# A change to a kernel

A Trainium2 kernel in Tile for eight cores. Each change is traced through the code before it is run; then its result is given, and at the end why.

## The inputs

From the reference program:

~~~python
kernel_name = 'mk_flamingo_gated_d1_seqx_r8_376c1c'
~~~

The reference program's inputs, by name, type and shape, before any split over the cores:

~~~text
x: bfloat16 [4, 256, 256]
ctx_512: bfloat16 [4, 256, 64]
g_xattn: bfloat16 [1]
g_ffn: bfloat16 [1]
L0_xattn_Wq: bfloat16 [2048, 256]
L0_xattn_w_kc_q: bfloat16 [16, 128, 192]
L0_xattn_w_kc_kv: bfloat16 [16, 128, 64]
L0_xattn_W_qr: bfloat16 [16, 192, 64]
L0_xattn_W_kr: bfloat16 [16, 64, 64]
L0_xattn_Wo: bfloat16 [256, 2048]
L0_ffn_in_gamma: bfloat16 [256]
L0_ffn_in_beta: bfloat16 [256]
L0_ffn_agg_w: bfloat16 [256, 256]
L0_ffn_agg_b: bfloat16 [256]
L0_ffn_pn_gamma: bfloat16 [256]
L0_ffn_pn_beta: bfloat16 [256]
L0_ffn_d1_w: bfloat16 [256, 1024]
L0_ffn_d1_b: bfloat16 [1024]
L0_ffn_d2_w: bfloat16 [1024, 256]
L0_ffn_d2_b: bfloat16 [256]
L0_ffn_bc_w: bfloat16 [256, 256]
L0_ffn_bc_b: bfloat16 [256]
L0_ffn_gate_w: bfloat16 [256, 256]
L0_ffn_gate_b: bfloat16 [256]
L0_ffn_out_gamma: bfloat16 [256]
L0_ffn_out_beta: bfloat16 [256]
~~~

## The kernel

This version passes the check below.

~~~python
import numpy as np
import ml_dtypes
from concourse import mybir
import concourse.bass as bass
BF = mybir.dt.bfloat16
F32 = mybir.dt.float32
AF = mybir.ActivationFunctionType
AX = mybir.AxisListType
ALU = mybir.AluOpType
GRP = [list(range(8))]
def input_shard_spec():
    c8 = ("core_a", "core_b", "hbm")
    return {
        "x": (("core_a", "core_b"), "hbm", None),
        "L0_xattn_Wq": (c8, None),
        "L0_xattn_w_kc_q": (c8, None, None),
        "L0_xattn_w_kc_kv": (c8, None, None),
        "L0_xattn_W_qr": (c8, None, None),
        "L0_xattn_W_kr": (c8, None, None),
        "L0_xattn_Wo": (None, c8),
    }
def _consts():
    ident = np.eye(128, dtype=np.float32)
    inv = 1.0 / 10000.0 ** (np.arange(0, 64, 2, dtype=np.float32) / np.float32(64))
    fr = np.arange(256, dtype=np.float32)[:, None] * inv[None, :].astype(np.float32)
    sin = np.repeat(np.sin(fr), 2, axis=-1)
    cos = np.repeat(np.cos(fr), 2, axis=-1)
    sin[:, :32] *= -1.0
    big = np.concatenate([ident, cos.reshape(128, 128), sin.reshape(128, 128)], axis=1)
    return np.ascontiguousarray(big.astype(ml_dtypes.bfloat16))
def kernel(tc, ins, outs):
    nc = tc.nc
    V, S, P, T, Y = nc.vector, nc.scalar, nc.gpsimd, nc.tensor, nc.sync
    out = outs[0]
    ctab = nc.inline_tensor(_consts(), name="ctab")
    def nosync(later, earlier):
        tc.add_manual_dep(later.ins, earlier.ins.name,
                          mybir.DependencyInfo(mybir.DependencyClass.NoSync, mybir.DependencyReason.DATA),
                          reason="order")
    with tc.sbuf_pool(name="sb", bufs=1) as sb, tc.psum_pool(name="pw", bufs=4) as pw, \
            tc.psum_pool(name="px", bufs=2) as px, tc.psum_pool(name="pc", bufs=2) as pc:
        def t_(shape, dt, name):
            return sb.tile(shape, dt, name=name)
        xo = t_([128, 256], BF, "xo")
        cst = t_([128, 384], BF, "cst")
        wq = t_([128, 2, 256], BF, "wq")
        kcq = t_([128, 2, 192], BF, "kcq")
        wqr = t_([96, 2, 2, 64], BF, "wqr")
        wkr = t_([64, 2, 64], BF, "wkr")
        kv = t_([128, 8, 64], BF, "kv")
        wo = t_([128, 2, 256], BF, "wo")
        kckv = t_([128, 2, 64], BF, "kckv")
        vecs = t_([128, 256], BF, "vecs")
        gb = t_([128, 2], BF, "gb")
        aggw = t_([128, 2, 256], BF, "aggw")
        gatew = t_([128, 2, 256], BF, "gatew")
        bcw = t_([128, 2, 256], BF, "bcw")
        d1 = t_([128, 2, 1024], BF, "d1")
        d2 = t_([128, 8, 256], BF, "d2")
        w2 = lambda n: ins["L0_ffn_" + n].rearrange("(c p) f -> p c f", p=128)
        ident = cst[:, 0:128]
        cos = cst[:, 128:256].rearrange("p (c d) -> p c d", c=2)
        sin = cst[:, 256:384].rearrange("p (c d) -> p c d", c=2)
        mhalf = t_([128, 1], F32, "mhalf")
        onesb = t_([128, 128], BF, "onesb")
        kTd = t_([128, 1024], BF, "kTd")
        kTz = t_([128, 2, 1024], BF, "kTz")
        kvd = t_([128, 8, 130], BF, "kvd")
        wqrT = t_([128, 2, 96], BF, "wqrT")
        wkrT = t_([128, 2, 64], BF, "wkrT")
        qlz = t_([128, 4, 32], BF, "qlz")
        tt = t_([128, 2, 2], BF, "tt")
        eps0 = t_([128, 1], F32, "eps0")
        epsc = t_([128, 1], F32, "epsc")
        epsz = t_([128, 1], F32, "epsz")
        tg = t_([128, 2], F32, "tg")
        warm = t_([128, 4], F32, "warm")
        xlg = t_([128, 4], BF, "xlg")
        xag = t_([128, 256], BF, "xag")
        xlall = t_([128, 8, 4], BF, "xlall")
        xall = t_([128, 8, 256], BF, "xall")
        vall = t_([128, 8, 256], BF, "vall")
        plall = t_([128, 8, 2], F32, "plall")
        cxall = t_([128, 8, 128], BF, "cxall")
        fall = t_([128, 8, 256], BF, "fall")
        def rstd_of(var_ap, eps, name):
            ve = t_([128, 1], F32, name + "_ve")
            V.tensor_scalar_add(ve[:], var_ap, eps)
            r = t_([128, 1], F32, name + "_r")
            P.tensor_tensor(r[:], ve[:], mhalf[:], op=ALU.pow)
            return r
        ET = mybir.EngineType
        with tc.collective(replica_groups=GRP, sems=6,
                           shared_outs=[xlall[:], xall[:], vall[:], plall[:], cxall[:], fall[:]]) as cc, \
                tc.manual_schedule(engines={ET.PE, ET.Activation, ET.DVE, ET.Pool, ET.SP}):
            s_l, s_x, s_p, s_v, s_c, s_f = cc.sems
            Y.dma_start(out=xo[:], in_=ins["x"][0])
            S.dma_start(out=wq[:], in_=ins["L0_xattn_Wq"].rearrange("(h k) d -> k h d", k=128))
            Y.dma_start(out=cst[:], in_=ctab[:, :])
            S.dma_start(out=kcq[:], in_=ins["L0_xattn_w_kc_q"].rearrange("h k q -> k h q"))
            Y.dma_start(out=kv[:].rearrange("p (b c) d -> p b c d", c=2),
                        in_=ins["ctx_512"].rearrange("b (p c) d -> p b c d", c=2))
            for c, E_ in ((0, S), (1, Y)):
                E_.dma_start(out=wqr[:, c], in_=ins["L0_xattn_W_qr"][:, c * 96:(c + 1) * 96, :].rearrange("h q r -> q h r"))
            Y.dma_start(out=wkr[:], in_=ins["L0_xattn_W_kr"].rearrange("h d r -> d h r"))
            S.dma_start(out=wo[:], in_=ins["L0_xattn_Wo"].rearrange("(c p) k -> p c k", p=128))
            Y.dma_start(out=kckv[:], in_=ins["L0_xattn_w_kc_kv"].rearrange("h k d -> k h d"))
            S.dma_start(out=aggw[:], in_=w2("agg_w"))
            V.memset(mhalf[:], -0.5)
            V.memset(warm[:], 0.5)
            V.memset(kTz[0:64, 1, :], 0.0)
            V.memset(kTz[64:128, 0, :], 0.0)
            V.memset(onesb[:], 1.0)
            V.memset(kvd[:, :, 128:130], 1.0)
            V.memset(wkrT[:], 0.0)
            V.memset(qlz[:], 0.0)
            V.memset(tt[:], 1.0 / 256.0)
            V.memset(vecs[:], 0.0)
            V.memset(eps0[:], 1e-11 / (1.0 + 1e-6))
            V.memset(epsc[:], 1e-6)
            V.memset(epsz[:], 1e-6)
            S.activation(warm[:, 0:1], mhalf[:], AF.Tanh)
            Y.dma_start(out=gb[:, 0:1], in_=ins["g_xattn"].rearrange("(a b) -> a b", a=1).to_broadcast([128, 1]))
            Y.dma_start(out=gb[:, 1:2], in_=ins["g_ffn"].rearrange("(a b) -> a b", a=1).to_broadcast([128, 1]))
            for i, n in enumerate(["in_gamma", "in_beta", "agg_b", "pn_gamma", "pn_beta", "d2_b", "bc_b", "gate_b",
                                   "out_gamma", "out_beta"]):
                Y.dma_start(out=vecs[i:i + 1, :], in_=ins["L0_ffn_" + n].rearrange("(a b) -> a b", a=1))
            Y.dma_start(out=vecs[10:14, :], in_=ins["L0_ffn_d1_b"].rearrange("(a b) -> a b", a=4))
            Y.dma_start(out=gatew[:], in_=w2("gate_w"))
            Y.dma_start(out=bcw[:], in_=w2("bc_w"))
            st = t_([128, 6], F32, "st")
            V.bn_stats(st[:], xo[:])
            mv = t_([128, 2], F32, "mv")
            V.bn_aggr(mv[:], st[:])
            r0 = rstd_of(mv[:, 1:2], 1e-5, "ln0")
            pxl = px.tile([128, 4], F32, name="pxl", tag="x")
            for c in range(2):
                T.matmul(pxl[:, 2 + c:3 + c], xo[:, c * 128:(c + 1) * 128], ident[:, 127:128], start=True, stop=True)
            x0 = t_([128, 256], BF, "x0")
            V.tensor_scalar(x0[:], xo[:], mv[:, 0:1], r0[:, 0:1], op0=ALU.subtract, op1=ALU.mult)
            pa = [pw.tile([96, 2, 256], F32, name=f"pa{qc}", tag="w") for qc in range(2)]
            for qc in range(2):
                for h in range(2):
                    T.matmul(pa[qc][:, h, :], kcq[:, h, qc * 96:(qc + 1) * 96], wq[:, h, :], start=True, stop=True)
            for c in range(2):
                T.matmul(pxl[:, c:c + 1], x0[:, c * 128:(c + 1) * 128], ident[:, 127:128], start=True, stop=True)
            pxt = px.tile([128, 2, 128], BF, name="pxt", tag="x")
            for c in range(2):
                T.transpose(pxt[:, c, :], x0[:, c * 128:(c + 1) * 128], ident)
            V.tensor_copy(xlg[:], pxl[:])
            V.tensor_copy(xag[:], pxt[:].rearrange("p c f -> p (c f)"))
            n = cc.remote_dma_broadcast_einops(xlall[:], xlg[:], remote_sem=s_l, repeat="R p f -> S p R f")
            cc.wait_inc(s_l, n, acquire=[xlall[:]])
            n = cc.remote_dma_broadcast_einops(xall[:], xag[:], remote_sem=s_x, repeat="R p f -> S p R f")
            cc.wait_inc(s_x, n, acquire=[xall[:]])
            P.dma_start(out=d1[:], in_=w2("d1_w"))
            xv = xall[:].rearrange("p r (c f) -> p r c f", c=2)
            tcs = t_([128, 8, 64], BF, "tcs")
            tsn = t_([128, 8, 64], BF, "tsn")
            kv4 = kv[:].rearrange("p (b c) d -> p b c d", c=2)
            ts4 = tsn[:].rearrange("p (b c) d -> p b c d", c=2)
            bc4 = lambda a, lo, hi: a[:, :, lo:hi].unsqueeze(1).to_broadcast([128, 4, 2, hi - lo])
            V.tensor_mul(ts4[:, :, :, 0:32], kv4[:, :, :, 32:64], bc4(sin, 0, 32))
            V.tensor_mul(ts4[:, :, :, 32:64], kv4[:, :, :, 0:32], bc4(sin, 32, 64))
            pwr = px.tile([128, 2, 128], BF, name="pwr", tag="x")
            for c in range(2):
                T.transpose(pwr[:, c, 0:96], wqr[:, c].rearrange("q h r -> q (h r)"), ident[0:96, 0:96])
            pkr = px.tile([128, 64], BF, name="pkr", tag="x")
            T.transpose(pkr[:], wkr[:].rearrange("d h r -> d (h r)"), ident[0:64, 0:64])
            a1 = t_([96, 2, 2, 256], BF, "a1")
            for qc in range(2):
                S.copy(a1[:, qc], pa[qc][:])
            V.tensor_copy(wqrT[:], pwr[:, :, 0:96])
            for h in range(2):
                V.tensor_copy(wkrT[h * 64:(h + 1) * 64, h, :], pkr[h * 64:(h + 1) * 64, :])
            V.tensor_mul(tcs[:].rearrange("p (b c) d -> p b c d", c=2), kv4, bc4(cos, 0, 64))
            pw2 = px.tile([96, 2, 128], F32, name="pw2", tag="x")
            for qc in range(2):
                T.matmul(pw2[:, qc, :], wqrT[:, qc, :], wkrT[:].rearrange("p h d -> p (h d)"), start=True, stop=True)
            w2s = t_([96, 2, 128], BF, "w2s")
            S.copy(w2s[:], pw2[:])
            for i in range(2):
                V.tensor_add(kvd[:, :, i * 64:(i + 1) * 64], tcs[:], tsn[:])
            pq = px.tile([128, 2, 128], F32, name="pq", tag="x")
            for c in range(2):
                for h in range(2):
                    for qc in range(2):
                        T.matmul(pq[:, c, h * 64:(h + 1) * 64], a1[:, qc, h, c * 128:(c + 1) * 128],
                                 w2s[:, qc, h * 64:(h + 1) * 64], start=(qc == 0), stop=(qc == 1))
            qf = t_([128, 2, 128], BF, "qf")
            S.copy(qf[:], pq[:])
            pwt = pw.tile([128, 2, 2, 128], BF, name="pwt", tag="w")
            for h in range(2):
                for oc in range(2):
                    T.transpose(pwt[:, h, oc, :], wo[:, oc, h * 128:(h + 1) * 128], ident)
            woT = t_([128, 2, 256], BF, "woT")
            V.tensor_copy(woT[:], pwt[:].rearrange("p h o f -> p h (o f)"))
            pkt = pw.tile([128, 1024], BF, name="pkt", tag="w")
            for i in range(8):
                T.transpose(pkt[:, i * 128:(i + 1) * 128], kvd[:, i, 0:128], ident)
            pl_ = px.tile([128, 4], F32, name="pql", tag="x")
            for c in range(2):
                T.matmul(pl_[:], qf[:, c, :], xlall[:, 1:8:2, c], start=(c == 0), stop=(c == 1))
            V.tensor_copy(kTd[:], pkt[:])
            V.tensor_copy(qlz[0:64, :, 0:1], pl_[0:64, :].unsqueeze(2))
            V.tensor_copy(qlz[64:128, :, 1:2], pl_[64:128, :].unsqueeze(2))
            S.copy(kTz[0:64, 0, :], pkt[0:64, :])
            V.tensor_copy(kTz[64:128, 1, :], pkt[64:128, :])
            psl = px.tile([128, 256], F32, name="psl", tag="x")
            for b in range(4):
                T.matmul(psl[b * 32:(b + 1) * 32, :], qlz[:, b, :], kTd[:, b * 256:(b + 1) * 256], start=True, stop=True)
            qT = t_([128, 1024], BF, "qT")
            pqt = [pw.tile([128, 4, 128], F32, name=f"pqt{i}", tag="w") for i in range(2)]
            for n2 in range(2):
                for c in range(2):
                    T.matmul(pqt[n2][:], qf[:, c, :], xv[:, n2 * 4:(n2 + 1) * 4, c, :], start=(c == 0), stop=(c == 1))
            nml = t_([128, 1], F32, "nml")
            V.tensor_reduce(nml[:], psl[:], axis=AX.X, op=ALU.max, negate=True)
            el = t_([128, 256], BF, "el")
            S.activation(el[:], psl[:], AF.Exp, bias=nml[:, 0:1])
            V.tensor_copy(qT[:, 0:512], pqt[0][:].rearrange("p a b -> p (a b)"))
            S.activation(tg[:], gb[:], AF.Tanh)
            pv = px.tile([128, 256], F32, name="pv", tag="x")
            for h in range(2):
                T.matmul(pv[h * 64:(h + 1) * 64, :], kckv[:, h, :], woT[:, h, :], start=True, stop=True)
            pet = px.tile([128, 2, 128], BF, name="pet", tag="x")
            for k in range(2):
                T.transpose(pet[:, k, :], el[:, k * 128:(k + 1) * 128], ident)
            vf = t_([128, 256], BF, "vf")
            S.activation(vf[:], pv[:], AF.Copy, scale=tg[:, 0:1])
            elT = t_([128, 2, 2, 4], BF, "elT")
            V.tensor_copy(elT[:].rearrange("p k h b -> p k b h"),
                          pet[:].rearrange("p k (b j) -> p k b j", j=32)[:, :, :, 0:2])
            S.copy(qT[:, 512:1024], pqt[1][:].rearrange("p a b -> p (a b)"))
            E = t_([128, 8, 2, 256], BF, "E")
            nm = t_([128, 4, 2, 2], BF, "nm")
            exps = []
            def M(b, u):
                psc = pw.tile([128, 2, 256], F32, name="psc", tag="w")
                T.matmul(psc[:], qT[:, (2 * b + u) * 128:(2 * b + u + 1) * 128], kTz[:, :, b * 256:(b + 1) * 256],
                         start=True, stop=True)
                V.tensor_reduce(nm[:, b, u, :], psc[:], axis=AX.X, op=ALU.max, negate=True)
            def X(b, h):
                pst = pw.tile([128, 2, 256], F32, name="pst", tag="w")
                for k in range(2):
                    for u in range(2):
                        o = pst[:, k, u * 128:(u + 1) * 128]
                        T.matmul(o, kTz[:, h, b * 256 + k * 128:b * 256 + (k + 1) * 128],
                                 qT[:, (2 * b + u) * 128:(2 * b + u + 1) * 128], start=True, stop=False)
                        T.matmul(o, nm[:, b, u, h:h + 1].to_broadcast([128, 128]), ident, start=False, stop=True)
                exps.append(S.activation(E[:, 2 * b + h], pst[:], AF.Exp))
            cxn = t_([128, 8, 128], BF, "cxn")
            def N(b):
                pcx = px.tile([128, 2, 2, 65], F32, name="pcx", tag="x")
                for u in range(2):
                    for h in range(2):
                        for k in range(2):
                            T.matmul(pcx[:, u, h, :], E[:, 2 * b + h, k, u * 128:(u + 1) * 128], kvd[:, 2 * b + k, 64:129],
                                     start=(k == 0), stop=(k == 1))
                rb = t_([128, 2, 2, 1], F32, f"rb{b}")
                V.reciprocal(rb[:], pcx[:, :, :, 64:65])
                cn = t_([128, 2, 2, 64], BF, f"cn{b}")
                V.tensor_mul(cn[:], pcx[:, :, :, 0:64], rb[:].to_broadcast([128, 2, 2, 64]))
                pct = px.tile([128, 2, 128], BF, name="pct", tag="x")
                for u in range(2):
                    T.transpose(pct[:, u, :], cn[:, u].rearrange("p h d -> p (h d)"), ident)
                S.copy(cxn[:, 2 * b:2 * b + 2, :], pct[:])
            pcl = px.tile([128, 12], F32, name="pcl", tag="x")
            for k in range(2):
                T.matmul(pcl[:, 4:12], onesb[:], elT[:, k].rearrange("p h b -> p (h b)"), start=(k == 0), stop=(k == 1))
            for h in range(2):
                for b in range(4):
                    for k in range(2):
                        T.matmul(pcl[h * 64:(h + 1) * 64, b:b + 1], kvd[:, 2 * b + k, 0:64], elT[:, k, h, b:b + 1],
                                 start=(k == 0), stop=(k == 1))
            rl = t_([128, 4], F32, "rl")
            for h in range(2):
                V.reciprocal(rl[h * 64:(h + 1) * 64, :], pcl[h * 64:(h + 1) * 64, 4 + 4 * h:8 + 4 * h])
            xl8 = t_([128, 2, 4], F32, "xl8")
            V.tensor_scalar_mul(xl8[:], xlall[:, 1:8:2, 2:4].rearrange("p b c -> p c b"), 0.125)
            cl = t_([128, 4], BF, "cl")
            V.tensor_mul(cl[:], pcl[:, 0:4], rl[:])
            M(0, 0)
            ppl = px.tile([128, 2, 4], F32, name="ppl", tag="x")
            for c in range(2):
                T.matmul(ppl[:, c, :], vf[:, c * 128:(c + 1) * 128], cl[:], start=True, stop=True)
            pls = t_([128, 8, 2], F32, "pls")
            for u in range(2):
                V.tensor_add(pls[:].rearrange("p (b u) c -> p u c b", u=2)[:, u], ppl[:], xl8[:])
            n = cc.remote_dma_broadcast_einops(plall[:], pls[:], remote_sem=s_p, rearrange="R p S f -> S p R f")
            cc.wait_inc(s_p, n, acquire=[plall[:]])
            P.dma_start(out=d2[:], in_=w2("d2_w"))
            n = cc.remote_dma_broadcast_einops(vall[:], vf[:], remote_sem=s_v, repeat="R p f -> S p R f")
            cc.wait_inc(s_v, n, acquire=[vall[:]])
            M(0, 1)
            M(1, 0)
            X(0, 0)
            X(0, 1)
            pvc = px.tile([128, 2, 128], BF, name="pvc", tag="x")
            for c in range(2):
                T.transpose(pvc[:, c, :], vecs[:, c * 128:(c + 1) * 128], ident)
            vcb = t_([128, 2, 16], BF, "vcb")
            vcf = t_([128, 2, 16], F32, "vcf")
            V.tensor_copy(vcb[:], pvc[:, :, 0:16])
            V.tensor_copy(vcf[:], pvc[:, :, 0:16])
            g16 = t_([128, 2, 2], F32, "g16")
            V.tensor_scalar_mul(g16[:, 0, :], vcf[:, :, 0], float(16.0 / np.sqrt(1.0 + 1e-6)))
            V.tensor_scalar_mul(g16[:, 1, :], vcf[:, :, 3], 16.0)
            pca = px.tile([128, 2], F32, name="pca", tag="x")
            for i in range(2):
                for c in range(2):
                    T.matmul(pca[:, i:i + 1], aggw[:, c, i * 128:(i + 1) * 128], vcb[:, c, 1:2], start=(c == 0), stop=(c == 1))
            pc0 = px.tile([128, 8], F32, name="pc0", tag="x")
            for j in range(8):
                for c in range(2):
                    T.matmul(pc0[:, j:j + 1], d1[:, c, j * 128:(j + 1) * 128], vcb[:, c, 4:5], start=(c == 0), stop=(c == 1))
            ca = t_([128, 2], F32, "ca")
            V.tensor_add(ca[:], pca[:], vcf[:, :, 2])
            c0 = t_([128, 4, 2], F32, "c0")
            V.tensor_add(c0[:], pc0[:].rearrange("p (q c) -> p q c", c=2), vcf[:, :, 10:14].rearrange("p c q -> p q c"))
            def ln_stats(src, which, eps_t, name):
                ps = pc.tile([128, 2], F32, name="pss", tag="c")
                for c in range(2):
                    T.matmul(ps[:], tt[:, c, 0:1].to_broadcast([128, 128]), tt[:, c, :], start=(c == 0), stop=(c == 1))
                q = t_([128, 1], F32, name + "q")
                V.scalar_tensor_tensor(q[:], ps[:, 1:2], ps[:, 1:2], eps_t[:], op0=ALU.mult, op1=ALU.subtract)
                tcg = t_([128, 2], BF, name + "t")
                V.scalar_tensor_tensor(tcg[:], src, ps[:, 1:2], g16[:, which, :], op0=ALU.subtract, op1=ALU.mult)
                v = t_([128, 1], F32, name + "v")
                V.scalar_tensor_tensor(v[:], q[:], -256.0, ps[:, 0:1], op0=ALU.mult, op1=ALU.add)
                r = t_([128, 1], F32, name + "r")
                P.tensor_tensor(r[:], v[:], mhalf[:], op=ALU.pow)
                return r, tcg
            th = [t_([128, 2], F32, f"th{k}") for k in range(4)]
            step = {}
            def KA(k):
                r, tcg = ln_stats(th[k][:], 1, epsc, f"k{k}")
                thb = t_([128, 2], F32, f"thb{k}")
                V.tensor_add(thb[:], th[k][:], vcf[:, :, 5])
                pu = pc.tile([128, 8], F32, name="pu", tag="c")
                for j in range(8):
                    for c in range(2):
                        T.matmul(pu[:, j:j + 1], d1[:, c, j * 128:(j + 1) * 128], tcg[:, c:c + 1], start=(c == 0), stop=(c == 1))
                step[k] = (r, thb, pu)
            def KB(k):
                r, thb, pu = step[k]
                hh = t_([128, 8], F32, f"hh{k}")
                V.scalar_tensor_tensor(hh[:], pu[:], r[:, 0:1], c0[:].rearrange("p q c -> p (q c)"), op0=ALU.mult, op1=ALU.add)
                gg = t_([128, 8], BF, f"gg{k}")
                step["g"] = S.activation(gg[:], hh[:], AF.Gelu)
                pdl = pc.tile([128, 2], F32, name="pdl", tag="c")
                for c in range(2):
                    for j in range(8):
                        T.matmul(pdl[:, c:c + 1], d2[:, j, c * 128:(c + 1) * 128], gg[:, j:j + 1], start=(j == 0), stop=(j == 7))
                V.tensor_add(tt[:, :, 0], pdl[:], thb[:])
                if k < 3:
                    V.tensor_add(th[k + 1][:], pdl[:], thb[:])
            M(1, 1)
            yl = t_([128, 2], F32, "yl")
            V.tensor_reduce(yl[:], plall[:].rearrange("p r c -> p c r"), axis=AX.X, op=ALU.add)
            V.tensor_copy(tt[:, :, 0], yl[:])
            X(1, 0)
            X(1, 1)
            M(2, 0)
            sr, ycg = ln_stats(yl[:], 0, eps0, "s")
            pt = pc.tile([128, 2], F32, name="pt", tag="c")
            for i in range(2):
                for c in range(2):
                    T.matmul(pt[:, i:i + 1], aggw[:, c, i * 128:(i + 1) * 128], ycg[:, c:c + 1], start=(c == 0), stop=(c == 1))
            M(2, 1)
            V.scalar_tensor_tensor(tt[:, :, 0], pt[:], sr[:, 0:1], ca[:], op0=ALU.mult, op1=ALU.add)
            V.scalar_tensor_tensor(th[0][:], pt[:], sr[:, 0:1], ca[:], op0=ALU.mult, op1=ALU.add)
            M(3, 0)
            X(2, 0)
            X(2, 1)
            KA(0)
            M(3, 1)
            X(3, 0)
            X(3, 1)
            S.activation(warm[:, 1:2], mhalf[:], AF.Gelu)
            N(0)
            KB(0)
            N(1)
            KA(1)
            N(2)
            KB(1)
            N(3)
            n = cc.remote_dma_broadcast_einops(cxall[:], cxn[:], remote_sem=s_c, rearrange="R p S f -> S p R f")
            cc.wait_inc(s_c, n, acquire=[cxall[:]])
            KA(2)
            pog = pw.tile([128, 2, 256], F32, name="pog", tag="w")
            for i in range(2):
                T.matmul(pog[:, i, :], ident[:, 8 + i:9 + i].to_broadcast([128, 128]), vecs[:], start=True, stop=True)
            og = t_([128, 256], F32, "og")
            S.activation(og[:], pog[:, 0, :], AF.Copy, scale=tg[:, 1:2])
            KB(2)
            po = pw.tile([128, 256], F32, name="po", tag="w")
            for r in range(8):
                T.matmul(po[:], cxall[:, r, :], vall[:, r, :], start=(r == 0), stop=(r == 7))
            y = t_([128, 256], F32, "y")
            V.tensor_add(y[:], po[:], xo[:])
            sty = t_([128, 6], F32, "sty")
            V.bn_stats(sty[:], y[:])
            mvy = t_([128, 2], F32, "mvy")
            V.bn_aggr(mvy[:], sty[:])
            KA(3)
            r1 = rstd_of(mvy[:, 1:2], 1e-5, "ln1")
            x1 = t_([128, 256], BF, "x1")
            V.tensor_scalar(x1[:], y[:], mvy[:, 0:1], r1[:, 0:1], op0=ALU.subtract, op1=ALU.mult)
            px1 = px.tile([128, 2, 128], BF, name="px1", tag="x")
            for c in range(2):
                T.transpose(px1[:, c, :], x1[:, c * 128:(c + 1) * 128], ident)
            x1T = t_([128, 2, 128], BF, "x1T")
            S.copy(x1T[:], px1[:])
            pg = pw.tile([128, 256], F32, name="pg", tag="w")
            T.matmul(pg[:], ident[:, 7:8].to_broadcast([128, 128]), vecs[:], start=True, stop=False)
            for c in range(2):
                T.matmul(pg[:], x1T[:, c, :], gatew[:, c, :], start=False, stop=(c == 1))
            gate = t_([128, 256], F32, "gate")
            S.activation(gate[:], pg[:], AF.Tanh, scale=0.5)
            KB(3)
            V.tensor_scalar(gate[:], gate[:], 0.5, 0.5, op0=ALU.mult, op1=ALU.add)
            S.activation(warm[:, 2:3], warm[:, 3:4], AF.Ln)
            yb = t_([128, 256], F32, "yb")
            V.scalar_tensor_tensor(yb[:], pog[:, 1, :], tg[:, 1:2], y[:], op0=ALU.mult, op1=ALU.add)
            pbc = pc.tile([128, 256], F32, name="pbc", tag="c")
            T.matmul(pbc[:], ident[:, 6:7].to_broadcast([128, 128]), vecs[:], start=True, stop=False)
            for c in range(2):
                T.matmul(pbc[:], tt[:, c, 0:1].to_broadcast([128, 128]), bcw[:, c, :], start=False, stop=(c == 1))
            z = t_([128, 256], F32, "z")
            V.tensor_mul(z[:], pbc[:], gate[:])
            V.tensor_add(z[:], z[:], x1[:])
            stz = t_([128, 6], F32, "stz")
            V.bn_stats(stz[:], z[:])
            mvz = t_([128, 2], F32, "mvz")
            V.bn_aggr(mvz[:], stz[:])
            lz = t_([128, 1], F32, "lz")
            S.activation(lz[:], mvz[:, 1:2], AF.Ln, bias=epsz[:, 0:1])
            r2 = t_([128, 1], F32, "r2")
            S.activation(r2[:], lz[:], AF.Exp, scale=-0.5)
            V.scalar_tensor_tensor(z[:], z[:], mvz[:, 0:1], og[:], op0=ALU.subtract, op1=ALU.mult)
            fin = t_([128, 256], BF, "fin")
            V.scalar_tensor_tensor(fin[:], z[:], r2[:, 0:1], yb[:], op0=ALU.mult, op1=ALU.add)
            n = cc.remote_dma_broadcast_einops(fall[:], fin[:], remote_sem=s_f, repeat="R p f -> S p R f")
            cc.wait_inc(s_f, n, acquire=[fall[:]])
            Y.dma_start(out=out.rearrange("b (u p) f -> p (b u) f", p=128), in_=fall[:])
~~~

## The check

Each version is built for the chip and then run in the instruction-level simulator with its race detector on. The run must end, and the outputs must be finite and agree with the reference within bounds. A version can fail by a data race, a semaphore race, a deadlock, NaN or inf, wrong values, a read of memory that it has not written, or a refusal by the build. The simulator fills memory that was never written with NaN and refuses most reads of bytes that still belong to an earlier tile. Tile gives a tile its slot at its first write; tiles of one tag take their slots in the order in which the code first writes them, while other ready work may be reordered; a deadlock over slots is found when the kernel is built.

## Change 1, to the kernel above

~~~diff
--- before.py
+++ after.py
@@ -72,7 +72,6 @@
         tt = t_([128, 2, 2], BF, "tt")
         eps0 = t_([128, 1], F32, "eps0")
         epsc = t_([128, 1], F32, "epsc")
-        epsz = t_([128, 1], F32, "epsz")
         tg = t_([128, 2], F32, "tg")
         warm = t_([128, 4], F32, "warm")
         xlg = t_([128, 4], BF, "xlg")
@@ -97,20 +96,21 @@
             Y.dma_start(out=xo[:], in_=ins["x"][0])
             S.dma_start(out=wq[:], in_=ins["L0_xattn_Wq"].rearrange("(h k) d -> k h d", k=128))
             Y.dma_start(out=cst[:], in_=ctab[:, :])
-            S.dma_start(out=kcq[:], in_=ins["L0_xattn_w_kc_q"].rearrange("h k q -> k h q"))
+            wqr_in = lambda c: ins["L0_xattn_W_qr"][:, c * 96:(c + 1) * 96, :].rearrange("h q r -> q h r")
+            S.dma_start(out=wqr[:, 0], in_=wqr_in(0))
             Y.dma_start(out=kv[:].rearrange("p (b c) d -> p b c d", c=2),
                         in_=ins["ctx_512"].rearrange("b (p c) d -> p b c d", c=2))
-            for c, E_ in ((0, S), (1, Y)):
-                E_.dma_start(out=wqr[:, c], in_=ins["L0_xattn_W_qr"][:, c * 96:(c + 1) * 96, :].rearrange("h q r -> q h r"))
+            S.dma_start(out=kcq[:], in_=ins["L0_xattn_w_kc_q"].rearrange("h k q -> k h q"))
+            Y.dma_start(out=wqr[:, 1], in_=wqr_in(1))
             Y.dma_start(out=wkr[:], in_=ins["L0_xattn_W_kr"].rearrange("h d r -> d h r"))
-            S.dma_start(out=wo[:], in_=ins["L0_xattn_Wo"].rearrange("(c p) k -> p c k", p=128))
+            Y.dma_start(out=wo[:], in_=ins["L0_xattn_Wo"].rearrange("(c p) k -> p c k", p=128))
             Y.dma_start(out=kckv[:], in_=ins["L0_xattn_w_kc_kv"].rearrange("h k d -> k h d"))
-            S.dma_start(out=aggw[:], in_=w2("agg_w"))
+            V.memset(warm[:], 0.5)
+            S.activation(warm[:, 0:1], warm[:, 3:4], AF.Tanh)
+            V.memset(onesb[:], 1.0)
+            V.memset(kTz[0:64, 1, :], 0.0)
             V.memset(mhalf[:], -0.5)
-            V.memset(warm[:], 0.5)
-            V.memset(kTz[0:64, 1, :], 0.0)
             V.memset(kTz[64:128, 0, :], 0.0)
-            V.memset(onesb[:], 1.0)
             V.memset(kvd[:, :, 128:130], 1.0)
             V.memset(wkrT[:], 0.0)
             V.memset(qlz[:], 0.0)
@@ -118,10 +118,14 @@
             V.memset(vecs[:], 0.0)
             V.memset(eps0[:], 1e-11 / (1.0 + 1e-6))
             V.memset(epsc[:], 1e-6)
-            V.memset(epsz[:], 1e-6)
-            S.activation(warm[:, 0:1], mhalf[:], AF.Tanh)
+            def busy(n, cols=128):
+                pd = pc.tile([128, cols], F32, name="pd", tag="c")
+                for _ in range(n):
+                    T.matmul(pd[:], onesb[:], onesb[:].unsqueeze(1).to_broadcast([128, cols // 128, 128]), start=True, stop=True)
+            busy(7, 512)
             Y.dma_start(out=gb[:, 0:1], in_=ins["g_xattn"].rearrange("(a b) -> a b", a=1).to_broadcast([128, 1]))
             Y.dma_start(out=gb[:, 1:2], in_=ins["g_ffn"].rearrange("(a b) -> a b", a=1).to_broadcast([128, 1]))
+            Y.dma_start(out=aggw[:], in_=w2("agg_w"))
             for i, n in enumerate(["in_gamma", "in_beta", "agg_b", "pn_gamma", "pn_beta", "d2_b", "bc_b", "gate_b",
                                    "out_gamma", "out_beta"]):
                 Y.dma_start(out=vecs[i:i + 1, :], in_=ins["L0_ffn_" + n].rearrange("(a b) -> a b", a=1))
@@ -138,15 +142,15 @@
                 T.matmul(pxl[:, 2 + c:3 + c], xo[:, c * 128:(c + 1) * 128], ident[:, 127:128], start=True, stop=True)
             x0 = t_([128, 256], BF, "x0")
             V.tensor_scalar(x0[:], xo[:], mv[:, 0:1], r0[:, 0:1], op0=ALU.subtract, op1=ALU.mult)
+            for c in range(2):
+                T.matmul(pxl[:, c:c + 1], x0[:, c * 128:(c + 1) * 128], ident[:, 127:128], start=True, stop=True)
+            pxt = px.tile([128, 2, 128], BF, name="pxt", tag="x")
+            for c in range(2):
+                T.transpose(pxt[:, c, :], x0[:, c * 128:(c + 1) * 128], ident)
             pa = [pw.tile([96, 2, 256], F32, name=f"pa{qc}", tag="w") for qc in range(2)]
             for qc in range(2):
                 for h in range(2):
                     T.matmul(pa[qc][:, h, :], kcq[:, h, qc * 96:(qc + 1) * 96], wq[:, h, :], start=True, stop=True)
-            for c in range(2):
-                T.matmul(pxl[:, c:c + 1], x0[:, c * 128:(c + 1) * 128], ident[:, 127:128], start=True, stop=True)
-            pxt = px.tile([128, 2, 128], BF, name="pxt", tag="x")
-            for c in range(2):
-                T.transpose(pxt[:, c, :], x0[:, c * 128:(c + 1) * 128], ident)
             V.tensor_copy(xlg[:], pxl[:])
             V.tensor_copy(xag[:], pxt[:].rearrange("p c f -> p (c f)"))
             n = cc.remote_dma_broadcast_einops(xlall[:], xlg[:], remote_sem=s_l, repeat="R p f -> S p R f")
@@ -250,8 +254,9 @@
                         T.matmul(o, nm[:, b, u, h:h + 1].to_broadcast([128, 128]), ident, start=False, stop=True)
                 exps.append(S.activation(E[:, 2 * b + h], pst[:], AF.Exp))
             cxn = t_([128, 8, 128], BF, "cxn")
-            def N(b):
-                pcx = px.tile([128, 2, 2, 65], F32, name="pcx", tag="x")
+            ctx = {}
+            def N1(b):
+                pcx = pw.tile([128, 2, 2, 65], F32, name="pcx", tag="w")
                 for u in range(2):
                     for h in range(2):
                         for k in range(2):
@@ -261,10 +266,14 @@
                 V.reciprocal(rb[:], pcx[:, :, :, 64:65])
                 cn = t_([128, 2, 2, 64], BF, f"cn{b}")
                 V.tensor_mul(cn[:], pcx[:, :, :, 0:64], rb[:].to_broadcast([128, 2, 2, 64]))
+                ctx[b] = cn
+            def N2(b):
                 pct = px.tile([128, 2, 128], BF, name="pct", tag="x")
                 for u in range(2):
-                    T.transpose(pct[:, u, :], cn[:, u].rearrange("p h d -> p (h d)"), ident)
-                S.copy(cxn[:, 2 * b:2 * b + 2, :], pct[:])
+                    T.transpose(pct[:, u, :], ctx[b][:, u].rearrange("p h d -> p (h d)"), ident)
+                ctx[b] = pct
+            def N3(b):
+                S.copy(cxn[:, 2 * b:2 * b + 2, :], ctx[b][:])
             pcl = px.tile([128, 12], F32, name="pcl", tag="x")
             for k in range(2):
                 T.matmul(pcl[:, 4:12], onesb[:], elT[:, k].rearrange("p h b -> p (h b)"), start=(k == 0), stop=(k == 1))
@@ -294,6 +303,7 @@
             cc.wait_inc(s_v, n, acquire=[vall[:]])
             M(0, 1)
             M(1, 0)
+            M(1, 1)
             X(0, 0)
             X(0, 1)
             pvc = px.tile([128, 2, 128], BF, name="pvc", tag="x")
@@ -318,10 +328,12 @@
             V.tensor_add(ca[:], pca[:], vcf[:, :, 2])
             c0 = t_([128, 4, 2], F32, "c0")
             V.tensor_add(c0[:], pc0[:].rearrange("p (q c) -> p q c", c=2), vcf[:, :, 10:14].rearrange("p c q -> p q c"))
-            def ln_stats(src, which, eps_t, name):
+            def ln_sums():
                 ps = pc.tile([128, 2], F32, name="pss", tag="c")
                 for c in range(2):
                     T.matmul(ps[:], tt[:, c, 0:1].to_broadcast([128, 128]), tt[:, c, :], start=(c == 0), stop=(c == 1))
+                return ps
+            def ln_stats(ps, src, which, eps_t, name):
                 q = t_([128, 1], F32, name + "q")
                 V.scalar_tensor_tensor(q[:], ps[:, 1:2], ps[:, 1:2], eps_t[:], op0=ALU.mult, op1=ALU.subtract)
                 tcg = t_([128, 2], BF, name + "t")
@@ -333,21 +345,29 @@
                 return r, tcg
             th = [t_([128, 2], F32, f"th{k}") for k in range(4)]
             step = {}
-            def KA(k):
-                r, tcg = ln_stats(th[k][:], 1, epsc, f"k{k}")
+            def K_stats(k, ps):
+                r, tcg = ln_stats(ps, th[k][:], 1, epsc, f"k{k}")
                 thb = t_([128, 2], F32, f"thb{k}")
                 V.tensor_add(thb[:], th[k][:], vcf[:, :, 5])
+                step[k] = [r, thb, tcg]
+            def K_up(k):
+                tcg = step[k][2]
                 pu = pc.tile([128, 8], F32, name="pu", tag="c")
                 for j in range(8):
                     for c in range(2):
                         T.matmul(pu[:, j:j + 1], d1[:, c, j * 128:(j + 1) * 128], tcg[:, c:c + 1], start=(c == 0), stop=(c == 1))
-                step[k] = (r, thb, pu)
-            def KB(k):
-                r, thb, pu = step[k]
+                step[k].append(pu)
+            def K_act(k):
+                r, thb, _, pu = step[k]
                 hh = t_([128, 8], F32, f"hh{k}")
                 V.scalar_tensor_tensor(hh[:], pu[:], r[:, 0:1], c0[:].rearrange("p q c -> p (q c)"), op0=ALU.mult, op1=ALU.add)
+                step[k].append(hh)
+            def K_gelu(k):
                 gg = t_([128, 8], BF, f"gg{k}")
-                step["g"] = S.activation(gg[:], hh[:], AF.Gelu)
+                S.activation(gg[:], step[k][4][:], AF.Gelu)
+                step[k].append(gg)
+            def K_down(k):
+                thb, gg = step[k][1], step[k][5]
                 pdl = pc.tile([128, 2], F32, name="pdl", tag="c")
                 for c in range(2):
                     for j in range(8):
@@ -355,45 +375,64 @@
                 V.tensor_add(tt[:, :, 0], pdl[:], thb[:])
                 if k < 3:
                     V.tensor_add(th[k + 1][:], pdl[:], thb[:])
-            M(1, 1)
             yl = t_([128, 2], F32, "yl")
+            M(2, 0)
             V.tensor_reduce(yl[:], plall[:].rearrange("p r c -> p c r"), axis=AX.X, op=ALU.add)
             V.tensor_copy(tt[:, :, 0], yl[:])
             X(1, 0)
+            ps = ln_sums()
+            M(2, 1)
+            sr, ycg = ln_stats(ps, yl[:], 0, eps0, "s")
             X(1, 1)
-            M(2, 0)
-            sr, ycg = ln_stats(yl[:], 0, eps0, "s")
             pt = pc.tile([128, 2], F32, name="pt", tag="c")
             for i in range(2):
                 for c in range(2):
                     T.matmul(pt[:, i:i + 1], aggw[:, c, i * 128:(i + 1) * 128], ycg[:, c:c + 1], start=(c == 0), stop=(c == 1))
-            M(2, 1)
+            M(3, 0)
             V.scalar_tensor_tensor(tt[:, :, 0], pt[:], sr[:, 0:1], ca[:], op0=ALU.mult, op1=ALU.add)
             V.scalar_tensor_tensor(th[0][:], pt[:], sr[:, 0:1], ca[:], op0=ALU.mult, op1=ALU.add)
-            M(3, 0)
             X(2, 0)
+            ps = ln_sums()
+            M(3, 1)
+            K_stats(0, ps)
             X(2, 1)
-            KA(0)
-            M(3, 1)
+            K_up(0)
             X(3, 0)
+            N1(0)
             X(3, 1)
+            K_act(0)
             S.activation(warm[:, 1:2], mhalf[:], AF.Gelu)
-            N(0)
-            KB(0)
-            N(1)
-            KA(1)
-            N(2)
-            KB(1)
-            N(3)
+            N2(0)
+            N1(1)
+            N2(1)
+            N1(2)
+            K_gelu(0)
+            N3(0)
+            N3(1)
+            K_down(0)
+            ps = ln_sums()
+            N2(2)
+            N3(2)
+            K_stats(1, ps)
+            K_up(1)
+            N1(3)
+            K_act(1)
+            N2(3)
+            N3(3)
+            K_gelu(1)
             n = cc.remote_dma_broadcast_einops(cxall[:], cxn[:], remote_sem=s_c, rearrange="R p S f -> S p R f")
             cc.wait_inc(s_c, n, acquire=[cxall[:]])
-            KA(2)
+            K_down(1)
+            ps = ln_sums()
+            K_stats(2, ps)
+            K_up(2)
             pog = pw.tile([128, 2, 256], F32, name="pog", tag="w")
             for i in range(2):
                 T.matmul(pog[:, i, :], ident[:, 8 + i:9 + i].to_broadcast([128, 128]), vecs[:], start=True, stop=True)
             og = t_([128, 256], F32, "og")
             S.activation(og[:], pog[:, 0, :], AF.Copy, scale=tg[:, 1:2])
-            KB(2)
+            K_act(2)
+            K_gelu(2)
             po = pw.tile([128, 256], F32, name="po", tag="w")
             for r in range(8):
                 T.matmul(po[:], cxall[:, r, :], vall[:, r, :], start=(r == 0), stop=(r == 7))
@@ -401,28 +440,32 @@
             V.tensor_add(y[:], po[:], xo[:])
             sty = t_([128, 6], F32, "sty")
             V.bn_stats(sty[:], y[:])
+            K_down(2)
+            ps = ln_sums()
             mvy = t_([128, 2], F32, "mvy")
             V.bn_aggr(mvy[:], sty[:])
-            KA(3)
+            K_stats(3, ps)
             r1 = rstd_of(mvy[:, 1:2], 1e-5, "ln1")
+            K_up(3)
+            yb = t_([128, 256], F32, "yb")
+            V.scalar_tensor_tensor(yb[:], pog[:, 1, :], tg[:, 1:2], y[:], op0=ALU.mult, op1=ALU.add)
+            K_act(3)
+            K_gelu(3)
             x1 = t_([128, 256], BF, "x1")
             V.tensor_scalar(x1[:], y[:], mvy[:, 0:1], r1[:, 0:1], op0=ALU.subtract, op1=ALU.mult)
+            K_down(3)
             px1 = px.tile([128, 2, 128], BF, name="px1", tag="x")
             for c in range(2):
                 T.transpose(px1[:, c, :], x1[:, c * 128:(c + 1) * 128], ident)
             x1T = t_([128, 2, 128], BF, "x1T")
-            S.copy(x1T[:], px1[:])
+            V.tensor_copy(x1T[:], px1[:])
             pg = pw.tile([128, 256], F32, name="pg", tag="w")
             T.matmul(pg[:], ident[:, 7:8].to_broadcast([128, 128]), vecs[:], start=True, stop=False)
             for c in range(2):
                 T.matmul(pg[:], x1T[:, c, :], gatew[:, c, :], start=False, stop=(c == 1))
             gate = t_([128, 256], F32, "gate")
             S.activation(gate[:], pg[:], AF.Tanh, scale=0.5)
-            KB(3)
             V.tensor_scalar(gate[:], gate[:], 0.5, 0.5, op0=ALU.mult, op1=ALU.add)
-            S.activation(warm[:, 2:3], warm[:, 3:4], AF.Ln)
-            yb = t_([128, 256], F32, "yb")
-            V.scalar_tensor_tensor(yb[:], pog[:, 1, :], tg[:, 1:2], y[:], op0=ALU.mult, op1=ALU.add)
             pbc = pc.tile([128, 256], F32, name="pbc", tag="c")
             T.matmul(pbc[:], ident[:, 6:7].to_broadcast([128, 128]), vecs[:], start=True, stop=False)
             for c in range(2):
@@ -434,10 +477,7 @@
             V.bn_stats(stz[:], z[:])
             mvz = t_([128, 2], F32, "mvz")
             V.bn_aggr(mvz[:], stz[:])
-            lz = t_([128, 1], F32, "lz")
-            S.activation(lz[:], mvz[:, 1:2], AF.Ln, bias=epsz[:, 0:1])
-            r2 = t_([128, 1], F32, "r2")
-            S.activation(r2[:], lz[:], AF.Exp, scale=-0.5)
+            r2 = rstd_of(mvz[:, 1:2], 1e-6, "ln2")
             V.scalar_tensor_tensor(z[:], z[:], mvz[:, 0:1], og[:], op0=ALU.subtract, op1=ALU.mult)
             fin = t_([128, 256], BF, "fin")
             V.scalar_tensor_tensor(fin[:], z[:], r2[:, 0:1], yb[:], op0=ALU.mult, op1=ALU.add)
~~~

### Trace

1. Hunks in order.
- `epsz` is removed (tile and memset).
- DMAs are reordered: `wqr[:, 0]` and `kcq` on S; `wo` and `aggw` on Y.
- Memsets are reordered; the first Tanh reads `warm[:, 3:4]` instead of `mhalf`.
- `busy(7, 512)` adds seven matmuls into `pd`, tag "c".
- The `pxl`/`pxt` writes move before `pa` on PE.
- `N` splits into `N1` (`pcx`, now tag "w"), `N2` (`pct`, tag "x") and `N3` (S copy).
- `M(1, 1)` moves ahead of `X(0, 0)`.
- `ln_stats` splits into `ln_sums` and `ln_stats`; `KA`/`KB` split into `K_stats`, `K_up`, `K_act`, `K_gelu`, `K_down`.
- The main sequence is interleaved anew.
- Tail: `yb` moves earlier, `x1T` goes to V, `K_down(3)` precedes `px1`, and the Ln/Exp `r2` becomes `rstd_of(..., "ln2")`.

2. Removed names. `epsz`, `lz` and `step["g"]` have no remaining use. `r2 = rstd_of(...)` returns a [128,1] F32 tile, read as `r2[:, 0:1]`; eps 1e-6 matches the old bias. (var+eps)^-0.5 equals exp(-0.5 ln(var+eps)). `mhalf` is still set to -0.5, and the Pool operands `ve` and `mhalf` are both SBUF, which Pool can reach.

3. Loads. Is any tile left unloaded? `wqr_in(0)` and `wqr_in(1)` cover `0:96` and `96:192` as before; `wo`, `kcq` and `aggw` each keep one `dma_start`. Readers get Tile's semaphores, so the queue does not matter. `vecs` is memset by V before the row DMAs on Y. Warm Tanh reads column 3, memset one line before, and writes column 0. Closed.

4. `busy`. `pd` is [128,512] F32 = 2048 B, one bank, and N=512 is within the limit the Trainium skill's PSUM page gives. `V.memset(onesb[:], 1.0)` precedes it. The moving operand is `onesb[:].unsqueeze(1).to_broadcast([128, 4, 128])`, 512 columns with a zero step. Is a 2-D output against a 3-D moving operand refused? Element counts agree, 512 per partition; other matmuls here give both sides the same shape, so none exercises this form. The skill does not say the shapes must match in rank. It remains a small build risk. Nobody reads `pd`; its release needs only its PE writers, so it cannot hold a "c" slot for ever.

5. Start of PE. Order: `pxl[:, 2:4]`, `pxl[:, 0:2]`, `pxt`, `pa0`, `pa1`. Starts in the `pxl` bank clear bits only, and each column is a finished single matmul, so earlier columns keep their data. `xlg` reads columns 0 to 3, all written. `pwr` takes the "x" slot freed by V's `xlg` copy, which needs no later PE work.

6. Tag "w", 4 slots. The schedule is manual, so each engine follows code order. New order: M00, M01, M10, M11, X00, X01, M20, X10, M21, X11, M30, X20, M31, X21, X30, pcx0, X31, pcx1, pcx2, pcx3, pog, po, pg. Does any first write wait on a release that needs later PE work?
- First: X00 reuses M00's slot, released by V's reduce before `pls`; its `nm[:, 0, 0:2, 0]` come from M00 and M01.
- Middle: X10 needs `nm` of b=1, from M10 and M11, both earlier. M31 waits on M21's reduce, which V issues before `ln_stats(..., "s")`, and M21 precedes on PE. X21 waits on X11, freed by an S exp.
- `pcx0` waits on X20's slot, freed by its exp on S; it reads E[0] and E[1], from X00 and X01. X31 follows in M31's slot, freed by V's reduce before `K_stats(0)`.
- Last: `pcx3` uses pcx0's slot, freed by `cn0`; `pog` uses X31's.
No cycle. `pcx` is 260 floats, 1040 B, within one bank; its groups run one after another, so a later start does not disturb an open sum.

7. Tag "c", 2 slots: pd, pss_s, pt, pss0, pu0, pdl0, pss1, pu1, pdl1, and so on to pu3, pdl3, pbc. `pt` needs `ycg`, made by V after M21's reduce; M21 is before `pt` on PE. `pss0` needs `tt` from `pt`, which V writes after M30's reduce; M30 is issued before `pss0`. `pu0` needs pt's slot, freed by the `th[0]` write. `pdl0` follows pss0, freed in `K_stats(0)`. `pss1` needs pu0 freed by `hh0`; `pu1` needs pdl0 freed by the `tt` and `th[1]` adds, which V issues ahead of `K_stats(1)`. Steps 2 and 3 repeat this. `pbc` needs pu3, freed by `hh3`. Closed.

8. Tag "x" around `N2`. pca and pc0 are freed by `ca` and `c0`. pct0 and pct1 follow; pct2 needs pct0 released by `N3(0)`. S order is warm Gelu, `K_gelu(0)`, `N3(0)`, `N3(1)`. `K_gelu(0)` needs `hh0`, from pu0 on PE before X30 and `r` on Pool. PE reaches `N2(2)` only after `K_down(0)`, which needs that same `gg0`. No wait points backwards. pct3 takes pct1's slot after `N3(1)`. px1 takes pct2's.

9. The four `cxn` copies, for columns 0:2, 2:4, 4:6 and 6:8, all precede the cx broadcast, so it sends written bytes. Pool holds `K_stats(1)`'s pow before it and `K_stats(2)`'s after; the same split was there as `KA(1)` and `KA(2)`. `s_c` still has one broadcast and one `wait_inc`. PE's `po` now stands before `K_down(2)`, but nothing feeding the broadcast depends on `K_down(2)`.

10. List indices. After `K_stats`: [r, thb, tcg]; `K_up` makes four, and `K_act` unpacks four before appending `hh` at 4; `gg` lands at 5. `K_down` reads 1 and 5. Each k calls them in that order. Every `ps` is consumed by the next `ln_stats` before rebinding.

11. Values of `tt`. Each `ln_sums` follows the write of `tt[:, :, 0]` for its step, and `tt[:, :, 1]` stays 1/256. `K_down(3)` writes the final `tt` before `pbc` reads it. `th[k]` is written before `K_stats(k)`.

12. Tail. `yb` reads `pog[:, 1, :]` on V while S may read `pog[:, 0, :]` for `og`: same bank, two engines. The PSUM page says even reads collide; is the pair ordered? Tile serialises same-bank accesses by two engines within one tensor, and these are one tile. `yb` comes after `y`. `x1` is ready on V before the `tt` add, and PE's pdl3 needs only `gg3`, so px1 follows without a cycle. `x1T` on V copies BF16 PSUM to SBUF, allowed. The second `V.tensor_scalar(gate...)` still follows Tanh.

13. Forecast: a pass. The riskiest access is `N2(2)`'s reuse of pct0's slot, closed by `N3(0)` being ahead of it on S with only `K_gelu(0)` before. The residual doubt is the builder's treatment of the `pd` shape, then slot deadlock.

Verdict before the run: it passes the check (chance of passing: 83 in 100).

### Result

The version passed the check.

## Why change 1 passed

A near version read memory that it had not written, or went out of bounds:

~~~text
concourse.bass_interp.WorkerFailure: Worker process crashed during simulation: 3 (exit code 1), 5 (exit code 1), 6 (exit code 1), 7 (exit code 1), 8 (exit code 1)
Worker 3 raised RuntimeError: Attempt to read data for sbuf tensor warm_134 (id: 34) accessed memory that's uninitialized
(The other workers' errors are in this exception's `raised`, and on stderr.)
~~~

From that version to this one:

~~~diff
--- before.py
+++ after.py
@@ -103,9 +103,9 @@
             S.dma_start(out=kcq[:], in_=ins["L0_xattn_w_kc_q"].rearrange("h k q -> k h q"))
             Y.dma_start(out=wqr[:, 1], in_=wqr_in(1))
-            S.activation(warm[:, 0:1], warm[:, 3:4], AF.Tanh)
             Y.dma_start(out=wkr[:], in_=ins["L0_xattn_W_kr"].rearrange("h d r -> d h r"))
             Y.dma_start(out=wo[:], in_=ins["L0_xattn_Wo"].rearrange("(c p) k -> p c k", p=128))
             Y.dma_start(out=kckv[:], in_=ins["L0_xattn_w_kc_kv"].rearrange("h k d -> k h d"))
             V.memset(warm[:], 0.5)
+            S.activation(warm[:, 0:1], warm[:, 3:4], AF.Tanh)
             V.memset(onesb[:], 1.0)
             V.memset(kTz[0:64, 1, :], 0.0)
~~~

The easiest place to break was the first table warm-up. The change makes the Tanh read its own `warm` tile instead of `mhalf`, and moves both lines. It holds because `V.memset(warm[:], 0.5)` is traced directly before `S.activation(warm[:, 0:1], warm[:, 3:4], AF.Tanh)`, so Tile records a read after write and makes S wait for V. Column 3 then holds 0.5.

In the near version the same activation stands before `wkr`'s load, ahead of the memset. No earlier write exists to wait for; the later memset can only be ordered behind the read. Its message names the tile: `warm_134` "accessed memory that's uninitialized". Only the position of that one line differs between the two.

The rule comes from the code order and the message: Tile orders a read after the writes traced before it and cannot supply a value written later. In the kernel before the change, `mhalf` was memset before the Tanh that read it.

The other large risk, slot waits under the interleaved order, also closes: `pct2` takes the slot that `N3(0)` frees, `pss1` the one that `hh0` frees, and `pcx3` the one that `cn0` frees.

The trace in hindsight. The forecast was right. Step 3 decided it: "Warm Tanh reads column 3, memset one line before". Two slips change nothing. Step 12's "The second `V.tensor_scalar(gate...)`" is false: the code has one such line. Step 13's "`N3(0)` being ahead of it on S with only `K_gelu(0)` before" is false: `N2(2)` runs on PE, and the warm Gelu and the earlier exps also precede `N3(0)` on S, as step 8 lists for the Gelu. The recounts of slots for tags "w", "c" and "x", and of 260 floats as 1040 B, hold. The result settles step 4's doubt about the 2-D output with a 3-D moving operand, and the slot-deadlock doubt, for the builder and simulator; a chip run is not run.

To carry over. When a change moves a warm-up instruction or gives it a new source tile, check that the write of exactly those columns is traced before the read, since Tile orders the read only after writes already traced.
